# A change to a kernel

A Trainium2 kernel in raw Bass. Each change is traced through the code before it is run; then its result is given, and at the end why.

## The inputs

From the reference program:

~~~python
kernel_name = 'mk_decoder_preln_d2_seqx_r4_845cf4'
~~~

The reference program's inputs, by name, type and shape:

~~~text
x: float32 [8, 112, 512]
ctx_512: float32 [8, 375, 128]
L0_attn_Wq: float32 [512, 2048]
L0_attn_bq: float32 [2048]
L0_attn_Wk: float32 [512, 512]
L0_attn_bk: float32 [512]
L0_attn_Wv: float32 [512, 512]
L0_attn_bv: float32 [512]
L0_attn_Wo: float32 [2048, 512]
L0_attn_bo: float32 [512]
L0_attn_sinks: float32 [32]
L0_xattn_Wq: float32 [2048, 512]
L0_xattn_w_kc_q: float32 [16, 128, 384]
L0_xattn_w_kc_kv: float32 [16, 128, 128]
L0_xattn_W_qr: float32 [16, 384, 64]
L0_xattn_W_kr: float32 [16, 128, 64]
L0_xattn_Wo: float32 [512, 2048]
L0_ffn_w_fc: float32 [2048, 512]
L0_ffn_w_proj: float32 [512, 2048]
L1_attn_Wq: float32 [2048, 512]
L1_attn_Wk: float32 [512, 512]
L1_attn_Wv: float32 [512, 512]
L1_attn_Wo: float32 [512, 2048]
L1_xattn_Wq: float32 [512, 512]
L1_xattn_Wkv_expand: float32 [1024, 128]
L1_xattn_Wout: float32 [512, 512]
L1_ffn_Wg: float32 [2, 512, 8]
L1_ffn_bg: float32 [2, 8]
L1_ffn_Wup: float32 [6, 512, 256]
L1_ffn_bup: float32 [6, 256]
L1_ffn_Wsw: float32 [6, 256, 256]
L1_ffn_bsw: float32 [6, 256]
L1_ffn_Wdn: float32 [6, 256, 512]
L1_ffn_bdn: float32 [6, 512]
L1_ffn_Wsu: float32 [512, 512]
L1_ffn_bsu: float32 [512]
L1_ffn_Wsa: float32 [256, 256]
L1_ffn_bsa: float32 [256]
L1_ffn_Wsd: float32 [512, 512]
L1_ffn_bsd: float32 [512]
~~~

## The kernel

This version passes the check below. Parts that the changes do not touch are left out, as marked.

~~~python
from contextlib import ExitStack
from itertools import islice
import numpy as np
import concourse.bass as bass
from concourse import mybir
F = mybir.dt.float32
R = mybir.dt.float32r
A = mybir.AluOpType
ACT = mybir.ActivationFunctionType
AX = mybir.AxisListType
NB, S, D, L = 8, 112, 512, 375
T = NB * S
P, NT = 128, NB * S // 128
HT = 4 * S
# ... lines 15 to 20 left out
    at = 0
# ... lines 22 to 53 left out
def build(nc, g):
    where, order = stream_plan()
    piece = {}
# ... lines 57 to 61 left out
    with ExitStack() as ctx:
# ... lines 63 to 67 left out
        def at(name, shape, dt, off):
            return nc.alloc_sbuf_tensor_at(name, shape, dt, offset=off)
# ... lines 70 to 75 left out
        rSCR = region(22784)
# ... lines 77 to 81 left out
        XT = at("XT", [128, 2, 4, T], R, rXT)
# ... lines 83 to 89 left out
        PS = ctx.enter_context(nc.psum_tensor("PS", [128, 8, 512], F))
# ... lines 91 to 98 left out
        st6 = misc("st6", [P, 2, 4, 6])
        mv = misc("mv", [P, 2, 2])
        rs = misc("rs", [P, 2, 8])
# ... lines 102 to 107 left out
        eps = misc("eps", [128, 4])
        mvl = misc("mvl", [P, 2, 2])
        rsl = misc("rsl", [P, 2, 8])
# ... lines 111 to 119 left out
        xn = [at(f"xn{i}", [P, D], F, rSCR + 18432 + i * 2048) for i in range(2)]
# ... lines 121 to 131 left out
        ckm = [at(f"ckm{i}", [125, 3, 128], F, rKV + 27296 + i * 1536) for i in range(2)]
        tabT = at("tabT", [128, 2, L], F, rSCR)
        tabK = at("tabK", [125, 2, 3, 128], F, rSCR + 3008)
        Cf = [at(f"Cf{i}", [128, 128], F, rSCR + 6144 + i * 512) for i in range(2)]
        Mhl = [at(f"Mhl{i}", [128, 2, 4, 128], R, rSCR + 8192 + i * 4096) for i in range(2)]
        Krh = [at(f"Krh{i}", [128, 2, 128], R, o) for i, o in enumerate((rSCR + 16384, rSCR + 17408, rHL + 2 * PW * 4))]
        qrh = [at(f"qrh{i}", [128, 2, HT], R, (rSCR + 18432, rHL + 2 * PW * 4 + 1024)[i]) for i in range(2)]
        Sx = [at(f"Sx{i}", [S, 2, L], F, rSCR + i * 3008) for i in range(4)]
        QOX, KVX = rQO + 16 * 8 * S * 4, rKV + 24288
        qxh = [at(f"qxh{i}", [128, 4, S], R, QOX + i * 3584) for i in range(2)]
        qxl = [at(f"qxl{i}", [128, 4, S], R, QOX + i * 3584 + 1792) for i in range(2)]
        kxh = [at(f"kxh{i}", [128, L + 1], R, (KVX + 6080, KVX)[i]) for i in range(2)]
        kxl = [at(f"kxl{i}", [128, L + 1], R, (KVX + 3008, KVX + 1504)[i]) for i in range(2)]
        PX = [at(f"PX{i}", [125, 2, 3, S], F, rSCR + 12032 + i * 2688) for i in range(2)]
        VX = [at(f"VX{i}", [128, 2, D], R, rSCR + o) for i, o in enumerate((17408, 0, 4096, 8192))]
        wsum = [at(f"wsum{i}", [128, 1024], F, rXT + i * 4096) for i in range(4)]
        raw = [[at("raw0", [128, 16, D], F, rKV)], [at("raw1", [128, 14, D], F, rQO), at("raw1e", [128, 2, D], F, rQO + 57344)]]
        ter = [[at("ter0", [128, 16, D], R, rKV)], [at("ter1", [128, 14, D], R, rQO), at("ter1e", [128, 2, D], R, rQO + 57344)]]
        xz = [at(f"xz{i}", [P, D], F, rQO + 45056 + i * 2048) for i in range(4)]
        qs = at("qs", [P, 4, 16], F, rSCR + 22528)
        q6, qmv, qrs = qs[:, :, 0:6], qs[:, :, 6:8], qs[:, :, 8:16]
        MAGIC = 12582912.0
# ... lines 154 to 160 stand in the diff
        ACC = at("ACC", [P, NT, D], F, rKV + NT * D * 4)
        Hh = at("Hh", [128, 2, 2, T], R, rQO)
        Ph = [at(f"Ph{i}", [128, 2, 2, T], R, rQO + 14336 * (1 + i)) for i in range(2)]
        GG = [at(f"GG{i}", [128, 2, HT], F, rQO + 43008 + i * 3584) for i in range(2)]
        PR = [at(f"PR{i}", [128, 2, HT], F, rQO + 50176 + i * 3584) for i in range(2)]
        gt = at("gt", [P, NT, 8], F, rSCR)
        gw = at("gw", [P, NT, 8], F, rSCR + 224)
        rk = at("rk", [P, NT, 8], F, rSCR + 448)
        gs = at("gs", [P, NT, 4], F, rSCR + 672)
        c1 = at("c1", [P, NT, 8, 8], F, rSCR + 1024)
        c2 = at("c2", [P, NT, 8, 8], F, rSCR + 3072)
        lg = at("lg", [128, 2, HT], F, rSCR + 5120)
        gw3 = at("gw3", [P, NT, 24], R, rSCR + 8704)
        wT = at("wT", [24, T], R, rSCR + 9376)
        bias3 = at("bias3", [24, D], R, rSCR + 12960)
        brest = at("brest", [24, D], R, rSCR + 15008)
        third = at("third", [24, 2], F, rSCR + 17056)
        def C(name, p=128):
            o, n = CONST[name]
            return cst[0:p, o:o + n]
        def M(name, p=128):
# ... lines 182 to 189 left out
        def done(sem, *point, by=1):
            count[sem] = count.get(sem, 0) + by
            assert live[0] or (sem, point) not in value, (sem, point)
            value[sem, point] = count[sem]
            return handle(sem), by
        def landed(sem, *point):
            return done(sem, *point, by=16)
        def upon(sem, *point):
            return handle(sem), value[sem, point] if live[0] else 1
# ... lines 199 to 202 left out
        def q_at(half, s, idx):
            return QO[:, 1 + 8 * half + s:1 + 8 * half + s + 7:2, idx, :]
        def psv(bank, p0=0, p1=128):
            return PS[p0:p1, bank, 0:HT].rearrange("p (b s) -> p b s", b=4)
        def pairv(bank, p=S):
            return PS[0:p, bank:bank + 2, 0:HT].rearrange("p i (j s) -> p i j s", j=4)
        def mm3(e, out, lh, ll, rh, rl, start, stop):
            e.matmul(out, lh, rh, start=start, stop=False)
            e.matmul(out, lh, rl, start=False, stop=False)
            return e.matmul(out, ll, rh, start=False, stop=stop)
# ... lines 213 to 222 left out
        freed = {}
        def width(k):
            return WIDTH.get(order[k][0], PW)
        def slot(k):
            return HL[cut_no[k] % NHL]
        def load(e, k):
            n = width(k)
            if k >= NSTG:
                e.wait_ge(*(upon("pool_w", k - NSTG) if k - NSTG in cut_no else upon(*freed[k - NSTG])))
# ... lines 232 to 234 left out
        def round_w(e, k):
            n = width(k)
            e.wait_ge(*upon(f"sp_stg{k % NSTG}", k))
            if cut_no[k] >= NHL:
                e.wait_ge(*upon(*freed[cuts[cut_no[k] - NHL]]))
            e.activation(slot(k)[:, 0, 0:n], stg[k % NSTG][:, 0:n], ACT.Copy).then_inc(*done("act_w", k))
        def rest_w(e, k):
            n = width(k)
            e.wait_ge(*upon("act_w", k))
            e.tensor_tensor(slot(k)[:, 1, 0:n], stg[k % NSTG][:, 0:n], slot(k)[:, 0, 0:n].bitcast(F),
                            A.subtract).then_inc(*done("pool_w", k))
        def has_w(e, k):
            e.wait_ge(*upon("pool_w", k))
            return slot(k)
        def ln_front(e, tag, t, dst, held=None, mv=mv, rs=rs):
            k = t % 2
            e.bn_stats(st6[:, k, 0, :], x[:, t, :]).then_inc(*done("dve_ln", tag, t, "st"))
            e.wait_ge(*upon("dve_ln", tag, t, "st"))
            e.bn_aggr(mv[:, k, :], st6[:, k, 0:1, :].rearrange("p a c -> p (a c)")).then_inc(*done("dve_ln", tag, t, "mv"))
            e.wait_ge(*upon("act_ln", tag, t, "root"))
            e.reciprocal(rs[:, k, 2:3], rs[:, k, 1:2]).then_inc(*done("dve_ln", tag, t, "rstd"))
            if held:
                e.wait_ge(*upon(*held))
            e.wait_ge(*upon("dve_ln", tag, t, "rstd"))
            e.tensor_scalar(dst, x[:, t, :], mv[:, k, 0:1], rs[:, k, 2:3], A.subtract, A.mult).then_inc(*done("dve_ln", tag, t, "xn"))
        def ln_root(e, tag, t):
            e.wait_ge(*upon("dve_ln", tag, t, "mv"))
            e.activation(rs[:, t % 2, 1:2], mv[:, t % 2, 1:2], ACT.Sqrt, bias=eps[:, 0:1], scale=1.0).then_inc(*done("act_ln", tag, t, "root"))
        def ln_turn(e, tag, t, src, bank):
            e.wait_ge(*upon("dve_ln", tag, t, "xn"))
            turn4(e, src, bank).then_inc(*done("pe_ln", tag, t))
        def ln_hi(e, tag, t, bank):
            e.wait_ge(*upon("pe_ln", tag, t))
            e.activation(XTt(0, t), k4(bank), ACT.Copy).then_inc(*done("act_ln", tag, t, "hi"))
        def ln_lo(e, tag, t, bank):
            e.wait_ge(*upon("act_ln", tag, t, "hi"))
            e.tensor_tensor(XTt(1, t), k4(bank), XTt(0, t).bitcast(F), A.subtract).then_inc(*done("dve_ln", tag, t, "lo"))
# ... lines 272 to 274 left out
        def pe_proj0(e):
# ... lines 276 to 285 left out
            for b, vh in ((0, 0), (1, 0)):
                e.wait_ge(*upon("dve_ln", "x", b, "lo"))
# ... lines 288 to 292 left out
            for b in (2, 3):
                e.wait_ge(*upon("dve_ln", "x", b, "lo"))
                value0(e, b, 0)
                value0(e, b, 1)
            for u, (kind, i, half) in enumerate(units0):
# ... lines 298 to 300 left out
                if u == 0 or u == 2:
                    e.wait_ge(*upon("dve_ln", "x", 3 + 3 * half, "lo"))
# ... lines 303 to 312 left out
                if u < 2:
                    for t in range(4 + 2 * u, 6 + u):
                        e.wait_ge(*upon("dve_ln", "x", t - 4, "lo"))
# ... lines 316 to 329 left out
        def value0_out(e, b):
            e.wait_ge(*upon("pe_v0", b, 1))
            e.tensor_tensor(V[:, b, :], PS[0:S, b, :], bv[:, :], A.add).then_inc(*done("dve_v0", b))
        def act_proj0(e):
            e.wait_ge(*upon("dve_p0", "eps", 2))
# ... lines 335 to 448 left out
        def pe_att0(e):
            def scores(w):
# ... lines 451 to 459 left out
                for h in range(4):
                    for ab in range(2):
                        for i in range(4):
# ... lines 463 to 465 left out
                            if h == 3 and ab == 1:
                                last.then_inc(*done("pe_a0", "sc", w, i))
# ... lines 468 to 473 left out
            def turn(u):
                e.wait_ge(*upon("pool_a0", "p", u))
                e.wait_ge(*(upon("act_a0", "pt", u - 1) if u else upon("dve_v0", 5)))
# ... lines 477 to 479 left out
            def values(u):
                b, kvh = u // 4, 4 * (u // 2 % 2) + 2 * (u % 2)
                e.wait_ge(*upon("act_a0", "pt", u))
# ... lines 483 to 514 left out
        def act_att0(e):
            def turned(u):
# ... lines 517 to 519 left out
                e.activation(PT[u % 2][:, :, :].rearrange("p (i j) s -> p i j s", i=2), pairv(4),
                             ACT.Copy).then_inc(*done("act_a0", "pt", u))
            def power(u):
# ... lines 523 to 526 left out
                e.activation(Sk[k][:, :, :].rearrange("p (i j) s -> p i j s", i=2), unit0(u), ACT.Exp,
                             scale=0.125).then_inc(*done("act_a0", "exp", u))
            def out(u):
                e.wait_ge(*upon("pe_a0", "pv", u))
                g = 4 * (u % 2)
                e.activation(QO[:, u // 2, g:g + 4, :], psv(6 + u % 2), ACT.Copy).then_inc(*done("act_a0", "o", u))
            e.wait_ge(*upon("pe_ln", "x", NT - 1))
            e.activation(one[:, :], C("ident"), ACT.Copy)
            e.activation(maskR[:, :], C("mask0", S), ACT.Copy).then_inc(*done("act_a0", "mask"))
# ... lines 536 to 555 left out
        def dve_att0(e):
            def largest(u):
# ... lines 558 to 560 left out
                e.wait_ge(*upon("pe_a0", "sc", u // 2, 2 * (u % 2) + 1))
                e.tensor_reduce(nmr[:, k, :], unit0(u), AX.X, A.max, negate=True).then_inc(*done("dve_a0", "mx", u))
            def sums(u):
                k = u % 4
                e.wait_ge(*upon("act_a0", "exp", u))
                e.tensor_reduce(sm[:, k, :], Sk[k][:, :, :], AX.X, A.add).then_inc(*done("dve_a0", "sum", u))
                e.wait_ge(*upon("dve_a0", "sum", u))
                e.reciprocal(rc[:, k, :], sm[:, k, :]).then_inc(*done("dve_a0", "rc", u))
# ... lines 569 to 580 left out
        def pool_att0(e):
            def share(u):
# ... lines 583 to 585 left out
                e.tensor_tensor(p, p, b8(rc[:, k, :]), A.mult).then_inc(*done("pool_a0", "p", u))
# ... lines 587 to 595 left out
        def o_hi(e, tag, c, n=16):
# ... lines 597 to 602 left out
            e.activation(XT[:, 0, c % 4, :].rearrange("p (b s) -> p b s", b=NB), o_src(c, n),
                         ACT.Copy).then_inc(*done(f"act_{tag}", "hi", c))
        def o_lo(e, tag, c, n=16):
            hi = XT[:, 0, c % 4, :].rearrange("p (b s) -> p b s", b=NB)
            e.wait_ge(*upon(f"act_{tag}", "hi", c))
            e.tensor_tensor(XT[:, 1, c % 4, :].rearrange("p (b s) -> p b s", b=NB), o_src(c, n), hi.bitcast(F),
                            A.subtract).then_inc(*done(f"dve_{tag}", "lo", c))
# ... lines 610 to 612 left out
        def pe_out(e, tag, kind, n, ln, rows, held, skip_last=False, lows=None, beside=None):
            for c in range(n - 4):
                k = piece[kind, c // 2][0]
                w = has_w(e, k) if c % 2 == 0 else slot(k)
                e.wait_ge(*upon(f"dve_{tag}", "lo", c))
                for t in range(NT):
                    if c == 0 and t == NT - 1:
                        e.wait_ge(*held)
                    last = o_mm(e, c, n, t, w, c % 2 * 512)
                last.then_inc(*done(f"pe_{tag}", "c", c))
                if c % 2:
                    freed[k] = f"pe_{tag}", "c", c
            for t in range(NT):
                side = beside(t) if beside else ()
                for c in range(n - 4, n):
                    k = piece[kind, c // 2][0]
                    if t == 0:
                        if c % 2 == 0:
                            has_w(e, k)
                        e.wait_ge(*(lows(c) if lows else upon(f"dve_{tag}", "lo", c)))
                    last = o_mm(e, c, n, t, slot(k), c % 2 * 512)
                    if c < n - 1:
                        for _ in islice(side, 3):
                            pass
                last.then_inc(*done(f"pe_{tag}", "t", t))
                for _ in side:
                    pass
                if t:
                    ln_turn(e, ln, t - 1, rows(t - 1), t - 1)
            for c in (n - 3, n - 1):
# ... lines 643 to 651 stand in the diff
        def pe_o0(e):
            def beside(t):
                if t == 3:
                    yield from key_query(e, 0)
                if t == 4:
                    yield from key_query(e, 1, (0,))
                if t == 5:
                    yield from key_query(e, 1, (1,))
                    yield from token_query(e, 0)
            pe_out(e, "o0", "o0", 16, "lnx", std_rows, upon("act_a0", "o", U0 - 2), skip_last=True, beside=beside)
        def act_o0(e):
            for c in range(12):
                o_hi(e, "o0", c + 4)
                if c % 2 and c < 10:
                    round_w(e, piece["o0", 0][0] + 3 + c // 2)
            key_hi(e, 0)
            for t in range(NT):
                ln_root(e, "lnx", t)
                if t:
                    ln_hi(e, "lnx", t - 1, t - 1)
                if t == 2:
                    key_hi(e, 1)
# ... lines 674 to 694 left out
        def rotate_columns(e, b):
# ... lines 696 to 700 left out
            e.tensor_tensor(tm[64:128, :], kvT[0:64, b, :], tabT[0:64, 1, :], A.mult).then_inc(*done("dve_ctx", "r", b))
            e.wait_ge(*upon("dve_ctx", "r", b))
            e.tensor_tensor(kvT[:, b, :], kvT[:, b, :], tabT[:, 0, :], A.mult).then_inc(*done("dve_ctx", "c", b))
            e.wait_ge(*upon("dve_ctx", "c", b))
            e.tensor_tensor(kvT[:, b, :], kvT[:, b, :], tm[:, :], A.add).then_inc(*done("dve_ctx", "k", b))
        def rotate_rows(e, b):
            tk = ckm[b % 2]
            e.tensor_tensor(tk[:, :, 0:64], kvr[:, :, b, 64:128], tabK[:, 1, :, 0:64], A.mult)
            e.tensor_tensor(tk[:, :, 64:128], kvr[:, :, b, 0:64], tabK[:, 1, :, 64:128], A.mult).then_inc(*done("pool_ctx", "r", b))
            e.wait_ge(*upon("pool_ctx", "r", b))
            e.tensor_tensor(kvr[:, :, b, :], kvr[:, :, b, :], tabK[:, 0, :, :], A.mult).then_inc(*done("pool_ctx", "c", b))
            e.wait_ge(*upon("pool_ctx", "c", b))
            e.tensor_tensor(kvr[:, :, b, :], kvr[:, :, b, :], tk[:, :, :], A.add).then_inc(*done("pool_ctx", "k", b))
# ... lines 714 to 718 left out
        def key_query(e, hp, heads=(0, 1)):
            for e_ in heads:
# ... lines 721 to 725 left out
                else:
                    e.wait_ge(*upon("dve_ln", "lnx", 0, "lo"))
# ... lines 728 to 734 left out
        def token_query(e, hp):
# ... lines 736 to 741 left out
            else:
                e.wait_ge(*upon("dve_ln", "lnx", 2, "lo"))
# ... lines 744 to 752 left out
        def key_query_out(e, hp):
# ... lines 754 to 756 left out
            e.activation(Cf[hp % 2][:, :], PS[:, 0, 0:128], ACT.Copy).then_inc(*done("act_q", "C", hp))
        def token_query_hi(e, hp):
# ... lines 759 to 761 left out
            e.activation(Mhl[hp % 2][:, 0, :, :], PS[:, 2, :].rearrange("p (k c) -> p k c", k=4),
                         ACT.Copy).then_inc(*done("act_q", "M", hp))
        def token_query_lo(e, hp):
            e.wait_ge(*upon("act_q", "M", hp))
            e.tensor_tensor(Mhl[hp % 2][:, 1, :, :], PS[:, 2, :].rearrange("p (k c) -> p k c", k=4),
                            Mhl[hp % 2][:, 0, :, :].bitcast(F), A.subtract).then_inc(*done("dve_q", "M", hp))
        def key_hi(e, hp):
# ... lines 769 to 772 left out
            e.activation(Krh[hp % 3][:, 0, :], stg[k % NSTG][:, 576:704], ACT.Copy).then_inc(*done("act_q", "K", hp))
        def key_lo(e, hp):
            k = piece["kq", 2 * hp][0]
            e.wait_ge(*upon("act_q", "K", hp))
            e.tensor_tensor(Krh[hp % 3][:, 1, :], stg[k % NSTG][:, 576:704], Krh[hp % 3][:, 0, :].bitcast(F),
                            A.subtract).then_inc(*done("dve_q", "K", hp))
        def pe_q(e):
# ... lines 780 to 784 left out
            for st in range(2, 10):
# ... lines 786 to 790 left out
                for half in range(2):
                    if hp:
                        e.wait_ge(*upon("dve_q", "qr", hp - 1, half))
                    elif half:
                        ln_turn(e, "lnx", NT - 1, xn[0], NT - 1)
                        e.wait_ge(*upon("dve_ln", "lnx", NT - 1, "lo"))
                    else:
                        e.wait_ge(*upon("dve_ln", "lnx", 3, "lo"))
# ... lines 799 to 920 left out
        def x_scores(e, u):
            b, bank = u // 8, 2 * (u % 2)
# ... lines 923 to 932 left out
        def x_largest(e, u):
            bank = 2 * (u % 2)
# ... lines 935 to 973 left out
        def act_x(e):
            for st in range(UX + 3):
# ... lines 976 to 982 left out
                if st < UX:
                    k, bank = st % 4, 2 * (st % 2)
# ... lines 985 to 987 left out
                    for e_ in range(2):
                        last = e.activation(Sx[k][:, e_, :], PS[0:S, bank + e_, 0:L], ACT.Exp, bias=nm[:, k, e_:e_ + 1],
                                            scale=1.0, accum_out=sx[:, k, e_:e_ + 1])
# ... lines 991 to 1274 left out
        def act_ffn(e):
# ... lines 1276 to 1280 left out
            for st in range(NT + 2):
                f, p, r = at_step(st)
                for n in range(4):
                    if f is not None:
# ... lines 1285 to 1288 left out
                        e.activation(Gb[st % 3][:, n, :], PS[:, n, :], ACT.Gelu,
                                     scale=osc[:, f, 2:3]).then_inc(*done("act_f", "g", f, n))
# ... lines 1291 to 1307 left out
        def dve_ffn(e):
# ... lines 1309 to 1312 left out
            def scale(f):
# ... lines 1314 to 1343 left out
                e.tensor_scalar(xn[k][:, :], x[:, t, :], mvl[:, k, 0:1], rsl[:, k, 2:3], A.subtract, A.mult).then_inc(*done("dve_ln", "lnf", t, "xn"))
# ... lines 1345 to 1379 left out
        def project(e, w, col, half, bank):
            for kc in range(4):
                o = kc * 256 + col
                last = mm3(e, PS[:, bank, 0:HT], w[:, 0, o:o + 128], w[:, 1, o:o + 128],
                           XT[:, 0, kc, half * HT:(half + 1) * HT], XT[:, 1, kc, half * HT:(half + 1) * HT], kc == 0, kc == 3)
            return last
        def unit1(e, u):
# ... lines 1387 to 1390 left out
            if u == 0:
                e.wait_ge(*upon("act_f", "g", NT - 1, 3))
                e.wait_ge(*upon("dve_ln", "lnf", 3, "lo"))
            if u > 7:
                e.wait_ge(*upon("dve_p1", u - 8))
            project(e, slot(k), 128 * e_, half, u % 8).then_inc(*done("pe_p1", u))
            if u in ended1:
                freed[k] = "pe_p1", u
        def pe_proj1(e):
            for u in range(2, len(units1)):
                if u == 3:
                    ln_turn(e, "lnf", NT - 1, xn[0], 7)
                if u == 4:
                    e.wait_ge(*upon("dve_ln", "lnf", NT - 1, "lo"))
# ... lines 1405 to 1416 left out
        def act_proj1(e):
# ... lines 1418 to 1420 left out
            for vh in range(2):
                for b in range(NB):
                    e.wait_ge(*upon("pe_v1", vh, b))
                    e.activation(V[:, b, vh * 256:(vh + 1) * 256], PS[0:S, b, 0:256], ACT.Copy).then_inc(*done("act_v1", vh, b))
                round_w(e, piece["o1", 1 + vh][0])
        def dve_proj1(e):
            ln_lo(e, "lnf", NT - 1, 7)
            for u in range(len(units1)):
                u0, u1 = [rt[u % 2][:, j, :].rearrange("p (b s) -> p b s", b=4) for j in range(2)]
                bank = u % 8
# ... lines 1431 to 1435 left out
                e.tensor_tensor(u1[64:128], psv(bank, 0, 64), b4(C("sin1")[0:64]), A.mult).then_inc(*done("dve_p1", u))
        def pool_proj1(e):
            for u, (kind, i, e_, half) in enumerate(units1):
# ... lines 1439 to 1445 left out
                e.tensor_tensor(out, u0, u1, A.add).then_inc(*done("pool_p1", u))
# ... lines 1447 to 1450 left out
        def pe_att1(e):
            e.wait_ge(*upon("pool_p1", len(units1) - 1))
            e.wait_ge(*upon("act_v1", 1, 7))
            for st in range(U1 + 4):
                if st < U1:
                    b, s, bank = st // 2, st % 2, 2 * (st % 2)
# ... lines 1457 to 1462 left out
                    last.then_inc(*done("pe_a1", "sc", st))
                if 0 <= st - 3 < U1:
                    turn8(e, "a1", st - 3)
                if 0 <= st - 4 < U1:
                    u = st - 4
                    e.wait_ge(*upon("act_a1", "pt", u))
# ... lines 1469 to 1475 left out
        def turn8(e, tag, u):
            e.wait_ge(*upon(f"pool_{tag}", "p", u))
            if u:
                e.wait_ge(*upon(f"act_{tag}", "pt", u - 1))
# ... lines 1480 to 1482 left out
        def turned8(e, tag, u):
# ... lines 1484 to 1486 left out
            e.activation(PT[u % 2][:, :, :].rearrange("p (i j) s -> p i j s", i=2), pairv(4),
                         ACT.Copy).then_inc(*done(f"act_{tag}", "pt", u))
        def sum8(e, tag, u):
            k = u % 4
            e.wait_ge(*upon(f"act_{tag}", "exp", u))
            e.tensor_reduce(sm[:, k, :], Sb[k][:, :, :], AX.X, A.add).then_inc(*done(f"dve_{tag}", "sum", u))
            e.wait_ge(*upon(f"dve_{tag}", "sum", u))
            e.reciprocal(rc[:, k, :], sm[:, k, :]).then_inc(*done(f"dve_{tag}", "rc", u))
        def share8(e, tag, u):
            k = u % 4
            e.wait_ge(*upon(f"dve_{tag}", "rc", u))
            e.tensor_tensor(Sb[k][:, :, :], Sb[k][:, :, :], b8(rc[:, k, :]), A.mult).then_inc(*done(f"pool_{tag}", "p", u))
        def act_att1(e):
            for st in range(U1 + 4):
                if 0 <= st - 3 < U1:
                    turned8(e, "a1", st - 3)
                if st < U1:
                    k = st % 4
                    e.wait_ge(*upon("dve_a1", "sub", st))
                    e.activation(Sb[k][:, :, :], Sb[k][:, :, :], ACT.Exp, scale=128.0 ** -0.5).then_inc(*done("act_a1", "exp", st))
                if 0 <= st - 4 < U1:
                    u = st - 4
                    e.wait_ge(*upon("pe_a1", "pv", u))
                    e.activation(QO[:, u, :, :].rearrange("p (i j) s -> p i j s", i=2), pairv(6, 128),
                                 ACT.Copy).then_inc(*done("act_a1", "o", u))
# ... lines 1512 to 1515 left out
        def dve_att1(e):
            for st in range(U1 + 1):
                if st < U1:
                    k, bank = st % 4, 2 * (st % 2)
                    sb4 = Sb[k][:, :, :].rearrange("p (i j) s -> p i j s", i=2)
                    e.wait_ge(*upon("pe_a1", "sc", st))
                    e.tensor_reduce(mx[:, k, :], pairv(bank), AX.X, A.max).then_inc(*done("dve_a1", "max", st))
# ... lines 1523 to 1537 left out
        def act_o1(e):
            o1 = piece["o1", 0][0]
            for c in range(12):
# ... lines 1541 to 1543 left out
                if c == 6:
                    e.wait_ge(*upon("sp_kc"))
                    e.wait_ge(*upon("pe_a1", "pv", U1 - 1))
                    e.activation(KC[:, 0, :, :], kc_[:, :, :], ACT.Copy).then_inc(*done("act_o1", "kc"))
            for t in range(NT):
                if t == NT - 1:
                    round_w(e, o1 + 9)
                    round_w(e, o1 + 10)
                ln_root(e, "ln2", t)
                if t:
                    ln_hi(e, "ln2", t - 1, t - 1)
        def dve_o1(e):
            for c in range(12):
                o_lo(e, "o1", c + 4)
                if c == 6:
                    e.wait_ge(*upon("act_o1", "kc"))
                    e.tensor_tensor(KC[:, 1, :, :], kc_[:, :, :], KC[:, 0, :, :].bitcast(F), A.subtract).then_inc(*done("dve_o1", "kc"))
            for t in range(NT):
                residual(e, "o1", t)
                ln_front(e, "ln2", t, xn[t % 2][:, :], ("pe_ln", "ln2", t - 2) if t > 1 else None)
                if t:
                    ln_lo(e, "ln2", t - 1, t - 1)
        def pool_o1(e):
# ... lines 1567 to 1619 stand in the diff
                    if w:
                        e.wait_ge(*upon("act_a2", "exp", 2 * w - 2 + i // 2))
                    e.matmul(PS[0:S, i, 0:HT], one[0:S, 0:S], maskR[:, :].unsqueeze(1).to_broadcast([S, 4, S]), start=True,
                             stop=True)
                for c in range(4):
                    for i in range(4):
                        p = slice(32 * i, 32 * i + 32)
                        last = e.matmul(PS[0:S, i, c * S:(c + 1) * S], QO[p, 1 + 2 * w, c, :], K2[p, c, w * S:(w + 1) * S],
                                        start=False, stop=True, skip_group_check=True)
                        if c == 3:
                            last.then_inc(*done("pe_a2", "sc", w, i))
            def less(u):
                e.wait_ge(*upon("dve_a2", "mx", u))
                for i in range(2):
                    last = e.matmul(PS[0:S, 2 * (u % 2) + i, 0:HT], one[0:S, 0:S], r4(nmr[:, u % 4, 4 * i:4 * i + 4], S),
                                    start=False, stop=True, skip_group_check=True)
# ... lines 1636 to 1664 stand in the diff
            def power(u):
                if u > 3:
                    e.wait_ge(*upon("pe_a2", "tr", u - 4))
                e.wait_ge(*upon("pe_a2", "sub", u))
                e.activation(Sb[u % 4][:, :, :].rearrange("p (i j) s -> p i j s", i=2), pairv(2 * (u % 2)), ACT.Exp,
                             scale=float(np.float32(1.0) / np.sqrt(np.float32(32.0)))).then_inc(*done("act_a2", "exp", u))
            def turned(u):
                if u > 1:
                    e.wait_ge(*upon("pe_a2", "pv", u // 2 - 1))
                e.wait_ge(*upon("pe_a2", "tr", u))
                e.activation(PT[u % 2][:, :, :].rearrange("p (i j) s -> p i j s", i=2), pairv(4),
# ... lines 1676 to 1687 stand in the diff
                    hi(w - 2)
                if w < NB:
# ... lines 1690 to 1698 stand in the diff
                k = u % 4
                e.wait_ge(*upon("pe_a2", "sc", u // 2, 2 * (u % 2) + 1))
                e.tensor_reduce(nmr[:, k, :], pairv(2 * (u % 2)), AX.X, A.max, negate=True).then_inc(*done("dve_a2", "mx", u))
            for w in range(NB + 2):
                if 0 < w <= NB:
# ... lines 1704 to 1742 stand in the diff
        def first_piece(G):
            return first_up + 24 * (G // 8)
        def up_piece(G):
            return first_piece(G) + max(3 * (G % 8) - 1, 0)
        def sw_piece(G):
            return first_piece(G) + max(3 * (G % 8), 1)
        def dn_piece(G):
            return first_piece(G) + min(3 * (G % 8) + 4, 23)
        def half_of(ap, h):
            return ap[..., h * HT:(h + 1) * HT]
        def sums(G, t):
            return (x if G > 7 else ACC)[:, t, :]
        def pe_moe(e):
            def up(G, h):
                k = up_piece(G)
                w = has_w(e, k) if h == 0 else slot(k)
                for ch in range(2):
                    if G:
                        e.wait_ge(*upon("dve_m", "pr", G - 1, h, ch))
                    for kc in range(4):
                        o = kc * 256 + ch * 128
# ... lines 1764 to 1829 left out
            def turn(t):
                e.wait_ge(*upon("dve_m", "sum", 7, t))
                if t > 1:
                    e.wait_ge(*upon("dve_ln", "lnm", t - 2, "lo"))
# ... lines 1834 to 1836 left out
            for G in range(16):
                up(G, 0)
                if G == 0:
                    e.wait_ge(*upon("dve_ln", "lne", 4, "lo"))
                    ln_turn(e, "lne", NT - 1, RES[:, NT - 1, :], 4)
                    logits(0, 0)
                    e.wait_ge(*upon("dve_ln", "lne", NT - 1, "lo"))
                if G == 8:
                    turn(NT - 1)
                    logits(1, 0)
                    e.wait_ge(*upon("dve_ln", "lnm", NT - 1, "lo"))
# ... lines 1848 to 1865 left out
                if G == 7:
                    e.wait_ge(*upon("dve_ln", "lnm", 3, "lo"))
        def act_moe(e):
            def up(G, h):
                n = EXPERTS[G % 8]
                for ch in range(2):
# ... lines 1872 to 1874 left out
                    e.activation(half_of(Hh[:, 0, ch, :], h), PS[:, 2 * h + ch, 0:HT], ACT.Identity,
                                 bias=M("bup")[:, 2 * n + ch:2 * n + ch + 1], scale=1.0).then_inc(*done("act_m", "h", G, h, ch))
            def sw(G, h):
                n = EXPERTS[G % 8]
                for ch in range(2):
                    e.wait_ge(*upon("pe_m", "sw", G, h, ch))
                    e.activation(GG[h][:, ch, :], PS[:, 4 + ch, 0:HT], ACT.Silu, bias=M("bsw")[:, 2 * n + ch:2 * n + ch + 1],
                                 scale=1.0).then_inc(*done("act_m", "silu", G, h, ch))
                for ch in range(2):
# ... lines 1884 to 1886 left out
                    e.activation(half_of(Ph[G % 2][:, 0, ch, :], h), PR[h][:, ch, :], ACT.Copy).then_inc(*done("act_m", "p", G, h, ch))
# ... lines 1888 to 1890 left out
            def hi(t):
                e.wait_ge(*upon("pe_ln", "lnm", t))
                e.activation(XTt(0, t), k4(4 + t % 2), ACT.Copy).then_inc(*done("act_ln", "lnm", t, "hi"))
            for G in range(16):
# ... lines 1895 to 1899 left out
                if G % 8 == 2:
                    for j in range(2):
                        n = (4, 3)[j] * P
                        e.wait_ge(*upon("pe_g", "wT", G // 8, j))
                        e.activation(wT[:, j * 512:j * 512 + n], PS[0:24, 6 + j, 0:n], ACT.Copy).then_inc(*done("act_g", "wT", G // 8, j))
                up(G, 1)
                if G == 0:
                    e.wait_ge(*upon("sp_again", 1))
                    e.activation(bias3[:, :], M("bdn", 24), ACT.Copy).then_inc(*done("act_g", "bias"))
                next_w(up_piece(G))
                sw(G, 0)
                if G % 8 == 0:
                    for half in range(2):
                        e.wait_ge(*upon("pe_g", "rows", G // 8, half))
                        e.activation(lg[:, half, :], PS[:, 6 + half, 0:HT], ACT.Copy).then_inc(*done("act_g", "rows", G // 8, half))
# ... lines 1915 to 1934 left out
        def dve_moe(e):
# ... lines 1936 to 1997 left out
            def add(G, tiles):
# ... lines 1999 to 2015 left out
                e.tensor_tensor(XTt(1, t), k4(4 + t % 2), XTt(0, t).bitcast(F), A.subtract).then_inc(*done("dve_ln", "lnm", t, "lo"))
            def bias():
# ... lines 2018 to 2227 left out
def lay_out(I):
    f = np.float32
    where, _ = stream_plan()
    st = np.zeros((len(where), 128, PW), f)
# ... lines 2232 to 2271 left out
    q2, o2 = I["L1_xattn_Wq"].T, I["L1_xattn_Wout"].T.reshape(4, 128, 512)
# ... lines 2273 to 2319 left out
~~~

## The check

Each version is built for the chip and then run in the instruction-level simulator with its race detector on. The run must end, and the outputs must be finite and agree with the reference within bounds. A version can fail by a data race, a semaphore race, a deadlock, NaN or inf, wrong values, a read of memory that it has not written, or a refusal by the build. The simulator fills memory that was never written with NaN and refuses most reads of bytes that still belong to an earlier tile.

## Change 1, to the kernel above

~~~diff
--- before.py
+++ after.py
@@ -154,7 +154,7 @@
         Gb = [at(f"Gb{i}", [P, 4, D], F, rQO + 28672 + i * 8192) for i in range(3)]
         YT = [at(f"YT{i}", [128, 2, 4, P], R, rSCR + i * 4096) for i in range(4)]
         kc_ = at("kcf", [128, NB, S], F, rKV + 3584 * 8)
-        KC = at("KC", [128, 2, NB, S], R, rSCR)
+        KC = at("KC", [128, 2, NB, S], R, QOX)
         K2 = at("K2", [128, 4, T], F, rKV)
         V2 = at("V2", [S, NB, D], F, rKV + 4 * T * 4)
         RES = at("RES", [P, NT, D], F, rKV)
@@ -643,9 +643,9 @@
                 freed[piece[kind, c // 2][0]] = f"pe_{tag}", "t", NT - 1
             if not skip_last:
                 ln_turn(e, ln, NT - 1, rows(NT - 1), NT - 1)
-        def residual(e, tag, t):
+        def residual(e, tag, t, bank=None):
             e.wait_ge(*upon(f"pe_{tag}", "t", t))
-            e.tensor_tensor(x[:, t, :], PS[:, t, :], x[:, t, :], A.add).then_inc(*done(f"dve_{tag}", "x", t))
+            e.tensor_tensor(x[:, t, :], PS[:, t if bank is None else bank, :], x[:, t, :], A.add).then_inc(*done(f"dve_{tag}", "x", t))
             e.wait_ge(*upon(f"dve_{tag}", "x", t))
         def std_rows(t):
             return xn[t % 2]
@@ -1567,53 +1567,67 @@
             o1 = piece["o1", 0][0]
             for k in range(o1 + 3, o1 + 11):
                 rest_w(e, k)
+        def query2(e, u, bank):
+            half, i, e_ = u // 4, u // 2 % 2, u % 2
+            k = piece["q2", i][0]
+            if half == 0 and e_ == 0:
+                has_w(e, k)
+            project(e, slot(k), 128 * e_, half, bank).then_inc(*done("pe_q2", "q", u))
+            if half and e_:
+                freed[k] = "pe_q2", "q", u
+        def query2_out(e, u, bank):
+            half, i, e_ = u // 4, u // 2 % 2, u % 2
+            e.wait_ge(*upon("pe_q2", "q", u))
+            e.activation(q_at(half, 0, 2 * i + e_), psv(bank), ACT.Copy).then_inc(*done("act_q2", u))
+        def key2(e, c, half, bank):
+            w = slot(piece["kv2", 0][0])
+            mm3(e, PS[:, bank, 0:HT], w[:, 0, c * 128:(c + 1) * 128], w[:, 1, c * 128:(c + 1) * 128],
+                KC[:, 0, 4 * half:4 * half + 4, :], KC[:, 1, 4 * half:4 * half + 4, :], True, True).then_inc(*done("pe_q2", "k", c, half))
+        def value2(e, b, bank):
+            k = piece["kv2", 0][0]
+            w = slot(k)
+            mm3(e, PS[0:S, bank, :], KC[:, 0, b, :], KC[:, 1, b, :], w[:, 0, 512:1024], w[:, 1, 512:1024], True,
+                True).then_inc(*done("pe_q2", "v", b))
+            if b == NB - 1:
+                freed[k] = "pe_q2", "v", b
+        def value2_out(e, b, bank):
+            e.wait_ge(*upon("pe_q2", "v", b))
+            e.tensor_copy(V2[:, b, :], PS[0:S, bank, :]).then_inc(*done("dve_q2", "v", b))
+        K_BANK, Q_BANK = (7, 0, 1, 2), (3, 7, 0, 1)
         def pe_q2(e):
-            units = [(i, e_, half) for half in range(2) for i in range(2) for e_ in range(2)]
-            for u, (i, e_, half) in enumerate(units):
-                k = piece["q2", i][0]
-                if u == 0:
-                    e.wait_ge(*upon("dve_ln", "ln2", 3, "lo"))
-                if u < 4 and e_ == 0:
-                    has_w(e, k)
-                if u == 4:
+            has_w(e, piece["kv2", 0][0])
+            e.wait_ge(*upon("dve_o1", "kc"))
+            for c in range(4):
+                if c:
+                    e.wait_ge(*upon("dve_ln", "ln2", K_BANK[c], "lo"))
+                key2(e, c, 0, K_BANK[c])
+            e.wait_ge(*upon("dve_ln", "ln2", 3, "lo"))
+            for u in range(4):
+                if u:
+                    e.wait_ge(*upon("act_q2", "k", u - 1))
+                query2(e, u, Q_BANK[u])
+                if u == 1:
                     ln_turn(e, "ln2", NT - 1, xn[0], NT - 1)
-                    e.wait_ge(*upon("dve_ln", "ln2", NT - 1, "lo"))
-                project(e, slot(k), 128 * e_, half, u).then_inc(*done("pe_q2", "q", u))
-                if half and e_:
-                    freed[k] = "pe_q2", "q", u
-            k = piece["kv2", 0][0]
-            w = has_w(e, k)
-            e.wait_ge(*upon("dve_o1", "kc"))
-            for u in range(8):
-                c, half = u // 2, u % 2
-                e.wait_ge(*upon("act_q2", u))
-                mm3(e, PS[:, u, 0:HT], w[:, 0, c * 128:(c + 1) * 128], w[:, 1, c * 128:(c + 1) * 128],
-                    KC[:, 0, 4 * half:4 * half + 4, :], KC[:, 1, 4 * half:4 * half + 4, :], True,
-                    True).then_inc(*done("pe_q2", "k", u))
-            for b in range(NB):
-                e.wait_ge(*upon("dve_q2", "k", b))
-                mm3(e, PS[0:S, b, :], KC[:, 0, b, :], KC[:, 1, b, :], w[:, 0, 512:1024], w[:, 1, 512:1024], True,
-                    True).then_inc(*done("pe_q2", "v", b))
-            freed[k] = "pe_q2", "v", 7
+            e.wait_ge(*upon("act_q2", "k", 3))
+            value2(e, 0, 2)
+            e.wait_ge(*upon("dve_ln", "ln2", 4, "lo"))
+            value2(e, 1, 4)
         def act_q2(e):
-            for u in range(8):
-                half, i, e_ = u // 4, u // 2 % 2, u % 2
-                if u == 4:
-                    ln_hi(e, "ln2", NT - 1, NT - 1)
-                e.wait_ge(*upon("pe_q2", "q", u))
-                e.activation(q_at(half, 0, 2 * i + e_), psv(u), ACT.Copy).then_inc(*done("act_q2", u))
-            round_w(e, piece["o2", 0][0])
+            for c in range(4):
+                e.wait_ge(*upon("pe_q2", "k", c, 0))
+                e.activation(K2[:, c, 0:HT], PS[:, K_BANK[c], 0:HT], ACT.Copy).then_inc(*done("act_q2", "k", c))
+            query2_out(e, 0, Q_BANK[0])
+            query2_out(e, 1, Q_BANK[1])
+            ln_hi(e, "ln2", NT - 1, NT - 1)
+            query2_out(e, 2, Q_BANK[2])
+            query2_out(e, 3, Q_BANK[3])
         def dve_q2(e):
             ln_lo(e, "ln2", NT - 1, NT - 1)
-            for u in range(8):
-                c, half = u // 2, u % 2
-                e.wait_ge(*upon("pe_q2", "k", u))
-                e.tensor_copy(K2[:, c, half * HT:(half + 1) * HT], PS[:, u, 0:HT]).then_inc(*done("dve_q2", "k", u))
-            for b in range(NB):
-                e.wait_ge(*upon("pe_q2", "v", b))
-                e.tensor_copy(V2[:, b, :], PS[0:S, b, :]).then_inc(*done("dve_q2", "v", b))
+            value2_out(e, 0, 2)
+            value2_out(e, 1, 4)
         def pool_q2(e):
-            rest_w(e, piece["o2", 0][0])
+            pass
+        FILL = 7
         def pe_att2(e):
             def scores(w):
                 for i in range(4):
@@ -1636,29 +1650,61 @@
                 last.then_inc(*done("pe_a2", "sub", u))
             def values(w):
                 e.wait_ge(*upon("act_a2", "pt", 2 * w + 1))
-                if w > 1:
-                    e.wait_ge(*upon("dve_a2", "lo", w - 2))
+                e.wait_ge(*(upon("dve_a2", "lo", w - 1) if w else upon("dve_ln", "ln2", NT - 1, "lo")))
                 for c in range(4):
                     for i in range(4):
-                        last = e.matmul(PS[32 * i:32 * i + 32, 6 + w % 2, c * S:(c + 1) * S],
+                        last = e.matmul(PS[32 * i:32 * i + 32, 6, c * S:(c + 1) * S],
                                         V2[:, w, 128 * c + 32 * i:128 * c + 32 * i + 32], PT[i // 2][:, 4 * (i % 2) + c, :],
                                         start=True, stop=True)
                 last.then_inc(*done("pe_a2", "pv", w))
-            e.wait_ge(*upon("dve_q2", "v", 7))
+            def ahead(w):
+                if w < 4:
+                    if w:
+                        e.wait_ge(*upon("dve_q2", "v" if w == 3 else "k", *((2,) if w == 3 else (w - 1, 1))))
+                    else:
+                        e.wait_ge(*upon("act_q2", 1))
+                        e.wait_ge(*upon("dve_ln", "ln2", NT - 1, "lo"))
+                    query2(e, 4 + w, FILL)
+                elif 4 < w < 9:
+                    e.wait_ge(*upon("dve_q2", "v", min(w, NB - 1)))
+                    output2(e, w - 5, FILL)
+            def between(w):
+                if w < 4:
+                    e.wait_ge(*upon("act_q2", 4 + w))
+                    key2(e, w, 1, FILL)
+                elif w == 4:
+                    e.wait_ge(*upon("dve_q2", "v", 3))
+                    value2(e, 4, FILL)
+                elif w < 8:
+                    e.wait_ge(*upon("dve_o2", "x", w - 5))
+                    value2(e, w, FILL)
+            def behind(w):
+                if w in (2, 3):
+                    e.wait_ge(*upon("dve_q2", "k", w, 1))
+                    value2(e, w, FILL)
+            e.wait_ge(*upon("dve_q2", "v", 1))
             e.wait_ge(*upon("act_a2", "mask"))
+            e.wait_ge(*upon("act_q2", 3))
             for w in range(NB + 2):
+                if w == 4:
+                    e.wait_ge(*upon("act_q2", 7))
+                    e.wait_ge(*upon("dve_q2", "k", 3, 1))
                 if w < NB:
                     scores(w)
                 if w > 1:
                     turn8(e, "a2", 2 * w - 3)
+                ahead(w)
                 if w < NB:
                     less(2 * w)
                 if w > 1:
+                    e.wait_ge(*upon("dve_q2", "v", w - 2))
                     values(w - 2)
+                between(w)
                 if w < NB:
                     less(2 * w + 1)
                 if 0 < w <= NB:
                     turn8(e, "a2", 2 * w - 2)
+                behind(w)
         def parts2(hl, w):
             return XT[:, hl, :, w * S:(w + 1) * S]
         def act_att2(e):
@@ -1676,12 +1722,14 @@
                              ACT.Copy).then_inc(*done("act_a2", "pt", u))
             def hi(w):
                 e.wait_ge(*upon("pe_a2", "pv", w))
-                e.activation(parts2(0, w), psv(6 + w % 2), ACT.Copy).then_inc(*done("act_a2", "hi", w))
+                e.activation(parts2(0, w), psv(6), ACT.Copy).then_inc(*done("act_a2", "hi", w))
             e.wait_ge(*upon("pe_ln", "ln2", NT - 1))
             e.activation(maskR[:, :], C("mask1", S), ACT.Copy).then_inc(*done("act_a2", "mask"))
             for w in range(NB + 2):
                 if w > 1:
                     turned(2 * w - 3)
+                if w < 4:
+                    query2_out(e, 4 + w, FILL)
                 if w < NB:
                     power(2 * w)
                 if w > 1:
@@ -1690,9 +1738,9 @@
                     power(2 * w + 1)
                 if 0 < w <= NB:
                     turned(2 * w - 2)
-                if w == 1:
-                    round_w(e, piece["o2", 1][0])
-                if w == 2:
+                if w in (2, 4):
+                    round_w(e, piece["o2", w // 2 - 1][0])
+                if w == NB:
                     round_w(e, first_up)
         def dve_att2(e):
             def largest(u):
@@ -1704,39 +1752,105 @@
                     sum8(e, "a2", 2 * w - 1)
                 if w < NB:
                     largest(2 * w)
+                if 4 < w < 9:
+                    residual(e, "o2", w - 5, FILL)
+                if w < NB:
                     largest(2 * w + 1)
+                if w < 4:
+                    e.wait_ge(*upon("pe_q2", "k", w, 1))
+                    e.tensor_copy(K2[:, w, HT:2 * HT], PS[:, FILL, 0:HT]).then_inc(*done("dve_q2", "k", w, 1))
+                elif w < 8:
+                    value2_out(e, w, FILL)
                 if w > 1:
                     e.wait_ge(*upon("act_a2", "hi", w - 2))
-                    e.tensor_tensor(parts2(1, w - 2), psv(6 + w % 2), parts2(0, w - 2).bitcast(F),
+                    e.tensor_tensor(parts2(1, w - 2), psv(6), parts2(0, w - 2).bitcast(F),
                                     A.subtract).then_inc(*done("dve_a2", "lo", w - 2))
+                if 4 < w < 9:
+                    stats2(e, w - 5)
                 if w < NB:
                     sum8(e, "a2", 2 * w)
+                if w in (2, 3):
+                    value2_out(e, w, FILL)
         def pool_att2(e):
             for w in range(NB + 1):
                 if w:
                     share8(e, "a2", 2 * w - 1)
                 if w < NB:
                     share8(e, "a2", 2 * w)
-                if w == 1:
-                    rest_w(e, piece["o2", 1][0])
-                if w == 2:
+                if w in (2, 4):
+                    rest_w(e, piece["o2", w // 2 - 1][0])
+                if w == NB:
                     rest_w(e, first_up)
+        def output2(e, t, bank):
+            for c in range(4):
+                k = piece["o2", c // 2][0]
+                if t == 0 and c % 2 == 0:
+                    has_w(e, k)
+                s, o = slice(t * P, (t + 1) * P), c % 2 * 512
+                last = mm3(e, PS[:, bank, :], XT[:, 0, c, s], XT[:, 1, c, s], slot(k)[:, 0, o:o + 512], slot(k)[:, 1, o:o + 512],
+                           c == 0, c == 3)
+            last.then_inc(*done("pe_o2", "t", t))
+            if t == NT - 1:
+                for i in range(2):
+                    freed[piece["o2", i][0]] = "pe_o2", "t", t
+        def stat(t):
+            return ((q6[:, t, :], qmv[:, t, :], qrs[:, t, :]) if t < 4 else
+                    (st6[:, t % 2, 0, :], mv[:, t % 2, :], rs[:, t % 2, :]) if t < 6 else (st6[:, 0, 1, :], mvl[:, 0, :], rsl[:, 0, :]))
+        def stats2(e, t):
+            s6, m, r = stat(t)
+            e.bn_stats(s6, x[:, t, :]).then_inc(*done("dve_ln", "lne", t, "st"))
+            e.wait_ge(*upon("dve_ln", "lne", t, "st"))
+            e.bn_aggr(m, s6).then_inc(*done("dve_ln", "lne", t, "mv"))
+        def norm2(e, t):
+            s6, m, r = stat(t)
+            e.wait_ge(*upon("act_ln", "lne", t, "root"))
+            e.reciprocal(r[:, 2:3], r[:, 1:2]).then_inc(*done("dve_ln", "lne", t, "rstd"))
+            e.wait_ge(*upon("dve_ln", "lne", t, "rstd"))
+            e.tensor_scalar(RES[:, t, :], x[:, t, :], m[:, 0:1], r[:, 2:3], A.subtract, A.mult).then_inc(*done("dve_ln", "lne", t, "xn"))
+        def root2(e, t):
+            s6, m, r = stat(t)
+            e.wait_ge(*upon("dve_ln", "lne", t, "mv"))
+            e.activation(r[:, 1:2], m[:, 1:2], ACT.Sqrt, bias=eps[:, 0:1], scale=1.0).then_inc(*done("act_ln", "lne", t, "root"))
         def pe_o2(e):
-            pe_out(e, "o2", "o2", 4, "lne", lambda t: RES[:, t, :], None, skip_last=True, lows=lambda c: upon("dve_a2", "lo", NB - 1))
+            for t in range(4, NT):
+                e.wait_ge(*upon("dve_a2", "lo", NB - 1 if t == NT - 1 else t + 1))
+                if t == 4:
+                    e.wait_ge(*upon("act_a2", "pt", 2 * NB - 1))
+                output2(e, t, t)
+                if t > 4:
+                    ln_turn(e, "lne", t - 5, RES[:, t - 5, :], t - 5)
+            for t in range(2, NT - 1):
+                ln_turn(e, "lne", t, RES[:, t, :], t)
+            e.wait_ge(*upon("dve_ln", "lne", 3, "lo"))
         def act_o2(e):
-            for t in range(NT):
-                if t == NT - 1:
+            for t in range(4):
+                root2(e, t)
+            root2(e, 4)
+            ln_hi(e, "lne", 0, 0)
+            root2(e, 5)
+            ln_hi(e, "lne", 1, 1)
+            root2(e, 6)
+            for t in range(2, NT - 1):
+                ln_hi(e, "lne", t, t)
+                if t == 3:
                     for k in (1, 2):
                         round_w(e, first_up + k)
-                ln_root(e, "lne", t)
-                if t:
-                    ln_hi(e, "lne", t - 1, t - 1)
         def dve_o2(e):
-            for t in range(NT):
-                residual(e, "o2", t)
-                ln_front(e, "lne", t, RES[:, t, :])
-                if t:
-                    ln_lo(e, "lne", t - 1, t - 1)
+            e.wait_ge(*upon("pe_a2", "sc", NB - 1, 3))
+            norm2(e, 0)
+            residual(e, "o2", 4)
+            stats2(e, 4)
+            norm2(e, 1)
+            residual(e, "o2", 5)
+            stats2(e, 5)
+            ln_lo(e, "lne", 0, 0)
+            norm2(e, 2)
+            residual(e, "o2", 6)
+            stats2(e, 6)
+            ln_lo(e, "lne", 1, 1)
+            for t in range(3, NT):
+                norm2(e, t)
+                ln_lo(e, "lne", t - 1, t - 1)
         def pool_o2(e):
             for k in (1, 2):
                 rest_w(e, first_up + k)
~~~

### Trace

1. The hunks in order.
 - `KC` moves from `rSCR` to `QOX` (7168 bytes).
 - `residual` gains an optional bank.
 - The q2 phase becomes `query2`, `key2`, `value2` and outs, with banks `K_BANK` (7,0,1,2) and `Q_BANK` (3,7,0,1), and values 0 and 1 in banks 2 and 4. Semaphores are `pe_q2`, `act_q2`, `dve_q2`.
 - `FILL = 7`. `pe_att2` gains `ahead`, `between`, `behind`, and `values` uses bank 6 only.
 - `act_att2`: `query2_out(4 + w)`, bank 6, weight rounds at w 2, 4, 8.
 - `dve_att2`: K2 upper half, values 2 to 7, residual and stats of tiles 0 to 3. `pool_att2` follows the rounds.
 - New `output2`, `stat`, `stats2`, `norm2`, `root2`. The o2 phase computes tiles 4 to 6 in banks 4 to 6.

2. Sizes. NB=8, S=112, T=896, HT=448, NT=896/128=7. `KC` takes 2*8*112*4=7168 bytes at `rQO + 57344`. The first 16 slots of `QO` (index 0 to 15) end at 16*8*112*4=57344, where `KC` begins. `qxh`/`qxl` cover the same 7168 bytes and belong to the earlier cross attention. `qs` ends at rSCR+22528+256=22784, the exact length of `region(22784)`, and begins where `xn` ends (18432+4096). The space closes.

3. Does the prologue collide in PSUM? `key2(0,0)` goes to bank 7 after `upon("dve_o1","kc")`, which follows the ACT `kc` copy, itself issued after the last att1 copy on that engine's FIFO. Banks 0, 1, 2 wait for `lo` of tiles 0, 1, 2. Queries 0 to 3 use banks 3, 7, 0, 1 after `lo` 3 and act `k` 0, 1, 2. Value 0 in bank 2 waits for act `k` 3, and value 1 in bank 4 for `lo` 4. Half 0 reads tokens 0 to 447, tiles 0 to 3, covered by `lo` 3. Each reuse has its own wait.

4. Entry to `pe_att2`. `scores(0)` writes banks 0 to 3. The waits `dve_q2 v 1` and `act_q2 3` cover the readers of banks 0, 1, 2 and 3. `ahead(0)` waits for `act_q2 1` (bank 7 read) and `lo` 6 (the last tile in XT) before query 4. The ln turn left bank 6 busy, and that same `lo` 6 wait appears in `values(0)`.

5. Trip w=0 by hand. PE: scores 0, query 4 in bank 7, less 0, wait `act_q2 4`, key (0,1) in bank 7, less 1. ACT: `query2_out(4)`, power 0, power 1. DVE: largest 0, largest 1, copy of `k 0 1`, sum 0. No instruction needs a later one on its own queue. Trip w=1 starts with `upon("dve_q2","k",0,1)`, met by DVE in trip 0.

6. Trips 2 and 3. `ahead(2)` waits for `k 1 1`. `between(2)` issues the key, and `behind(2)` waits for `k 2 1` and issues value 2. DVE copies it at the end of its trip 2. `ahead(3)` waits for `v 2`, already issued in `behind(2)`. `behind(3)` issues value 3. These are consistent.

7. Trip 4. The waits `act_q2 7` and `k 3 1` refer to trip 3 work. `ahead(4)` matches neither branch, since the second needs `4 < w`. `between(4)` waits for `v 3` and issues value 4 in bank 7; DVE takes it with `value2_out(e, 4, FILL)`. After trip 4 the values issued are 0 to 4.

8. Semaphore count on `dve_q2`, in DVE order:
 - v0=1, v1=2, k0=3, k1=4
 - k2=5, v2=6, k3=7, v3=8
 - v4=9, v5=10

9. Trip 5 raises a question: which value does `ahead(5)` wait for? The line is `e.wait_ge(*upon("dve_q2", "v", min(w, NB - 1)))`. With w=5 this is min(5,7)=5, so v5, count 10. Bank 7 was last filled by value 4, whose read is v4, count 9. Is value 5 already issued on PE? Its only call is `value2(e, w, FILL)` in `between(5)`, and the loop runs `ahead(w)` before `between(w)`. The earlier calls cover b = 0, 1 (`pe_q2`), 2, 3 (`behind`) and 4 (`between(4)`). So PE has not issued it.

10. Can DVE supply the tenth increment otherwise? `value2_out(5)` begins with `e.wait_ge(*upon("pe_q2", "v", b))`, and `pe_q2 v 5` is incremented by the matmul behind the blocked wait. Moreover DVE in trip 5 first runs `residual(e, "o2", 0, FILL)`, which waits for `pe_o2 t 0`, incremented by `output2(e, 0, FILL)`, also directly behind that wait. Both paths return to PE. `upon` takes the count recorded for that exact point, so the value is not smaller. The body of `handle` is not printed, but nothing printed gives `dve_q2` another increment.

11. Could reordering free PE? The Trainium skill on TensorE states that its queue only pulls weight loads ahead of matmuls, while matmuls keep program order. The wait at `ahead(5)` therefore holds value 5 and output 0.

12. Remaining places, briefly. `output2(0)` reads tokens 0 to 127, windows 0 and 1; `values(2)` in trip 4 waited for `lo` 1. Tile 4 ends at 639 in window 5, wait `lo` 5; tile 5 ends at 767 in window 6, `lo` 6; tile 6 needs `lo` 7. `RES` overlays `K2` exactly (7*2048 = 4*896*4 = 14336) and `norm2(0)` follows the wait `sc NB-1 3`. The roots run to tile 6, matching `range(3, NT)`. The freeing of weight slots depends on left-out lines (`NHL`); `o2` rounds at w 2 and 4 come after q2 pieces end at query units 5 and 7.

13. Weighing. Steps 3 to 7 find no earlier fault in the attention start. The cycle of steps 9 and 10 holds on every schedule: PE waits for DVE's copy of value 5, and DVE waits for PE work queued after that wait. The forecast is a deadlock in trip w=5 of the second cross attention.

Verdict before the run: it deadlocks (chance of passing: 3 in 100).

### Result

The version deadlocked.

~~~text
DeadlockException: Deadlock detected!
simulate(): machine quiescent with 18 timeline(s) still parked — deadlock:
  core 0 I-12659: parked on SemWait { wait: SyncWait { sync_type: semaphore, id: 192, ant_name: Some("pe_a2"), wait_mode: sem_ge_imm, wait_value: Some(46), wait_reg: None }, receive_overhead_ns: 8 }
  core 0 I-15647: parked on SemWait { wait: SyncWait { sync_type: semaphore, id: 195, ant_name: Some("pe_o2"), wait_mode: sem_ge_imm, wait_value: Some(1), wait_reg: None }, receive_overhead_ns: 7 }
  core 0 I-17400: parked on SemWait { wait: SyncWait { sync_type: semaphore, id: 193, ant_name: Some("dve_a2"), wait_mode: sem_ge_imm, wait_value: Some(38), wait_reg: None }, receive_overhead_ns: 35 }
[cut]
~~~

## Trying a fix

Steps 9 and 10 found this cycle. The printed `pe_o2` wait for 1 is DVE in `residual(e, "o2", 0, FILL)`; recounted, `pe_a2` 46 is ACT at `less(10)` and `dve_a2` 38 is Pool at reciprocal 10. The repair must wait for value `w - 1`, bank 7's last copy, also at w=6 and 7.

~~~diff
--- before.py
+++ after.py
@@ -1667,5 +1667,5 @@
                     query2(e, 4 + w, FILL)
                 elif 4 < w < 9:
-                    e.wait_ge(*upon("dve_q2", "v", min(w, NB - 1)))
+                    e.wait_ge(*upon("dve_q2", "v", w - 1))
                     output2(e, w - 5, FILL)
             def between(w):
~~~

In trips 5 to 8 `output2` now waits for values 4 to 7, each copied by DVE in the trip before, so bank 7 is still read before it is overwritten. Trip 8 keeps its old count. `between` then waits for the residual of the same trip, whose matmuls are already issued. No slot or space changes. The remaining risk is a fault in the o2 tail, which no run has reached yet, or in left-out lines such as the weight slots. Chance of passing: 85 in 100.

The patched version passed the check.

The pass confirms that waiting for value `w - 1` breaks the cycle, and that no second fault in the `o2` tail or the left-out lines stops the simulator run; the patched version was not run on a chip. The patch cures the fault and adds no order: the awaited copy is the last read of bank 7 before `output2` overwrites it. No part of the change is given up.

## Why change 1 failed

The rule comes from the code: a queue must not wait for work that only its own later instructions enable. Before the change these lines kept it, because `pe_q2` issued all eight values, each into its own bank, before PE waited for `upon("dve_q2", "v", 7)`. A chip would hang too (not run): the Trainium skill on debugging hangs names unsatisfiable semaphore waits as a cause.

The trace in hindsight. The forecast was right, and steps 9 and 10 decided it. The count of 10 for v5 in step 8 recounts correctly. A false detail, without effect: step 5 says "Trip w=1 starts with `upon("dve_q2","k",0,1)`", but `scores(1)` precedes `ahead(1)` there. The patched version, which changes only this wait, settles for the simulator the prologue, bank and space questions of steps 2 to 7 and 12. The slot freeing in step 12 rested on left-out lines, as it said.

To carry over. When one PSUM bank is handed round inside a pipelined loop, check for each wait, in every trip, that whatever the awaited event needs from the waiting queue itself, directly or through other queues, is issued before the wait. Here the previous user of the bank was value `w - 1`, not value `w`.
